# A change to a kernel

A Trainium2 kernel in raw Bass. Each change is traced through the code before it is run; then its result is given, and at the end why.

## The inputs

The reference program's inputs, by name, type and shape:

~~~text
x: float32 [3125, 64]
src: int32 [103125]
dst: int32 [103125]
edge_attr_16: float32 [103125, 16]
edge_attr_64: float32 [103125, 64]
edge_attr_9: float32 [103125, 9]
L0_gnn_W_in: float32 [64, 128]
L0_gnn_b_in: float32 [128]
L0_gnn_eW1: float32 [4, 256, 64]
L0_gnn_eb1: float32 [4, 64]
L0_gnn_eW2: float32 [4, 64, 64]
L0_gnn_eb2: float32 [4, 64]
L0_gnn_nW1: float32 [4, 192, 128]
L0_gnn_nb1: float32 [4, 128]
L0_gnn_nW2: float32 [4, 128, 128]
L0_gnn_nb2: float32 [4, 128]
L0_gnn_W_out: float32 [128, 64]
L0_gnn_b_out: float32 [64]
L1_gnn_Wq: float32 [64, 128]
L1_gnn_Cqk: float32 [64, 9, 128]
L1_gnn_Cv: float32 [64, 9, 128]
L1_gnn_k_w1: float32 [64, 64]
L1_gnn_k_b1: float32 [64]
L1_gnn_k_w2: float32 [64, 128]
L1_gnn_k_b2: float32 [128]
L1_gnn_v_w1: float32 [64, 64]
L1_gnn_v_b1: float32 [64]
L1_gnn_v_w2: float32 [64, 128]
L1_gnn_v_b2: float32 [128]
L1_gnn_W_out: float32 [128, 64]
L1_gnn_W_self: float32 [64, 64]
L1_gnn_gamma: float32 [64]
L1_gnn_beta: float32 [64]
L2_gnn_W1: float32 [144, 64]
L2_gnn_b1: float32 [64]
L2_gnn_W2: float32 [64, 64]
L2_gnn_b2: float32 [64]
L2_gnn_W3: float32 [128, 64]
L2_gnn_b3: float32 [64]
~~~

## The kernel

This version passes the check below. Parts that the changes do not touch are left out, as marked.

~~~python
from contextlib import ExitStack
import concourse.bass as bass
from concourse import mybir
ALU = mybir.AluOpType
ACT = mybir.ActivationFunctionType
AX = mybir.AxisListType
F32 = mybir.dt.float32
BF16 = mybir.dt.bfloat16
I32 = mybir.dt.int32
P = 128
N = 3125
NE = 103125
NB = -(-N // P)
NPAD = NB * P
W = 8
EC = -(-NE // P)
# ... lines 17 to 23 left out
GT = 4
GE = GT * P
PER = {"s": 1, "d": 1}
TILES = {o: groups(PER[o]) * PER[o] for o in "sd"}
G = TILES["d"] // GT
D = 64
HID = 128
LAYERS = 4
AHEAD = 4
CH = 5
CHN = CH * P
HALF = CHN // 2
NCH = NB // CH
BIG = 1.0e30
NOKEY = 255
A, S = 16, 9
H, HD = 8, 16
# ... lines 41 to 43 left out
FD = F_NODE + 1
WD = OKV + FD
CHUNK = -(-TILES["d"] // (2 * (LAYERS - 1) * GT)) * GT
# ... lines 47 to 50 left out
EC8 = -(-EC // W) * W
KQ = 16
# ... lines 53 to 58 stand in the diff
        self.n = 0
    def at(self, ins, by=1):
        self.n += by
        ins.then_inc(self.sem, by)
class Turn:
    def __init__(self, n, unroll, t, j, fixed):
        self.n, self.u, self.t, self.j, self.fixed = n, unroll, t, j, fixed
    def live(self, s):
        return not self.fixed or 0 <= self.t - s < self.n
    def has(self, s, lag):
        return not self.fixed or self.t - s - lag >= 0
    def i(self, s):
        return self.t - s if self.fixed else self.t * self.u + (self.j - s)
    def buf(self, s, n=2):
        return (self.j - s) % n
    def uses(self, s, n=2):
        return (self.t - s) // n + 1 if self.fixed else self.t * (self.u // n) + (self.j - s) // n + 1
def turns(eng, n, depth, lead, body, unroll=2):
# ... lines 77 to 89 left out
def build(nc, x_in, src_in, dst_in, ea16, ea64, ea9, L0_W_in, L0_b_in, L0_eW1, L0_eb1, L0_eW2, L0_eb2, L0_nW1,
# ... lines 91 to 93 left out
    with ExitStack() as ctx:
        signals = {}
        def sig(name):
            if name not in signals:
                signals[name] = Signal(nc, ctx, name)
            return signals[name]
        def sb(name, shape, dt=F32):
            return ctx.enter_context(nc.sbuf_tensor(name, shape, dt))
        def dram(name, shape, dt=F32):
            return nc.dram_tensor(name, shape, dt, kind="Internal").ap()
        PS = ctx.enter_context(nc.psum_tensor("psum", [P, 8 * 512], F32))
        bank = [PS[:, b * 512:(b + 1) * 512] for b in range(8)]
        pe, dve, act, pool, sp = nc.tensor, nc.vector, nc.scalar, nc.gpsimd, nc.sync
        done = sig("dve_step")
        loaded = sig("loaded")
        def join():
            nc.all_engine_barrier()
        def meet():
            nc.multi_engine_barrier([mybir.EngineType.PE, mybir.EngineType.DVE, mybir.EngineType.Activation, mybir.EngineType.SP])
        def step(ins):
            done.at(ins)
            dve.wait_ge(done.sem, done.n)
# ... lines 116 to 121 left out
        ident = sb("ident", [P, P])
        lane = sb("lane", [P, 1])
        node_iota = sb("node_iota", [P, P])
        ones = sb("ones", [P, P])
        before = sb("before", [P, P])
# ... lines 127 to 130 left out
        shT = dram("shT", [S, TILES["d"] * P])
        nodeT = dram("nodeT", [1 + TILES["d"] * P])
# ... lines 133 to 138 stand in the diff
            iota_done.at(pool.iota(lane[:], [[0, 1]], base=0, channel_multiplier=1, allow_small_or_imprecise_dtypes=True))
        def constants_dve():
# ... lines 141 to 151 left out
        def split_bias(row3, parts3, work):
            hi, mid, low, left = work
# ... lines 154 to 160 left out
        slots, keyrow, gidx, key, blk = {}, {}, {}, {}, {}
# ... lines 162 to 167 left out
        xn = sb("xn", [P, NB, D])
        xT = sb("xT", [D, NPAD])
        xc = sb("xc", [P, CH * D])
        xr = dram("xr", [NPAD, D])
        sq = sb("sq", [P, NB, D])
# ... lines 173 to 176 left out
        ptab = sb("ptab", [P, NB * D])
# ... lines 178 to 194 left out
        def tmp(name, shape, dt=F32):
            return pre.enter_context(nc.sbuf_tensor(name, shape, dt))
# ... lines 197 to 212 stand in the diff
        pattern = tmp("pattern", [P, WD])
        tile_ends = tmp("tile_ends", [1, NB], I32)
        table = tmp("table", [P, TILES["s"], 2])
# ... lines 216 to 218 left out
        cnt = tmp("cnt", [P, NB])
        first = tmp("first", [P, NB])
        itot = tmp("itot", [P, NB], I32)
        ngr = tmp("ngr", [P, NB])
        gend = tmp("gend", [P, NB])
        hit = tmp("hit", [P, 7, NB])
# ... lines 225 to 230 stand in the diff
        kvw2 = tmp("kvw2", [P, OKV])
        kvb2r = tmp("kvb2r", [3, OKV])
        kvb2 = tmp("kvb2", [3, OKV], BF16)
        kvb2w = split_work("kvb2w", OKV, tmp)
        hi8, lo8, node8, pos8 = bucket8, pos8, onesw8, rank8
# ... lines 236 to 238 left out
        def ts(name, shape, dt=F32):
            return sorting.enter_context(nc.sbuf_tensor(name, shape, dt))
# ... lines 241 to 451 left out
            def turn(k):
                if k.live(0):
                    if k.has(0, 2):
                        dve.wait_ge(counted.sem, counted.n + k.i(0) - 1)
                    digits_of(k, 0)
# ... lines 457 to 461 left out
            def turn(k):
                if k.live(0):
                    i, j = k.i(0), k.buf(0)
                    pe.wait_ge(digits.sem, digits.n + i + 1)
                    pe.nop(nofuse=True)
                    for t in range(W):
                        ins = pe.matmul(bank[3][:, 0:NB], oh_lo[j][:, t, :], oh_hi[j][:, t, :], start=False, stop=True, skip_group_check=True)
                    ins.then_inc(counted.sem, 1)
# ... lines 470 to 479 left out
            def turn(k):
                if k.live(0):
                    i, j = k.i(0), k.buf(0)
                    if k.has(0, 2):
                        sp.wait_ge(turned_lo.sem, turned_lo.n + i - 1)
                        sp.nop(nofuse=True)
                    sp.dma_start(lo_bc[j][:], lorow[bass.ds(i * (W * P), W * P)].partition_broadcast(P)).then_inc(lo_in[j].sem, 16)
                    if k.has(0, 2):
                        sp.wait_ge(tie_set.sem, tie_set.n + i - 1)
                        sp.nop(nofuse=True)
                    sp.dma_start(node_bc[j][:], noderow[bass.ds(i * (W * P), W * P)].partition_broadcast(P)).then_inc(node_in[j].sem, 16)
# ... lines 491 to 518 left out
            def turn(k):
                if k.live(1):
                    i, j = k.i(1), k.buf(1)
                    act.wait_ge(prefixed.sem, prefixed.n + i + 1)
                    if k.has(1, 2):
                        act.wait_ge(gathered.sem, gathered.n + i - 1)
                    act.copy(snap[j][:], bank[4][:, 0:(W + 1) * NB]).then_inc(snapped.sem, 1)
# ... lines 526 to 791 left out
        def features_sp(g):
# ... lines 793 to 797 left out
            for to, in_ in ((sh_in[j], ea9), (attr_in[j], ea16)):
                for p0, p1 in WHOLE:
                    feats_in[j].at(sp.dma_start(to[p0:p1, :, :].rearrange("p c f -> p (c f)"),
                                                in_[p0 * EC:p1 * EC, :].rearrange("(p c) f -> p c f", c=EC)[:, c0:c0 + FC, :].rearrange("p c f -> p (c f)")), 16)
                if tail > 0:
# ... lines 803 to 808 stand in the diff
            for j in range(2):
# ... lines 810 to 816 left out
        def keys_pe(o, at):
            pe.wait_ge(done.sem, at)
# ... lines 819 to 840 left out
        def factor_pe():
            pe.wait_ge(done.sem, biases_split)
            pe.wait_ge(weights_in.sem, weights_in.n)
# ... lines 844 to 849 stand in the diff
                    pe.wait_ge(e_relu.sem, e_relu.n + i + 1)
# ... lines 851 to 874 left out
        def factor_act():
# ... lines 876 to 878 left out
            def turn(k):
# ... lines 880 to 892 left out
                if k.live(5):
                    i, j = k.i(5), k.buf(5, AHEAD)
                    lo = 2 + 4 * k.buf(5)
# ... lines 896 to 929 left out
        keys_dve("s", keyt)
# ... lines 931 to 938 stand in the diff
            e_loaded[j].n += 16 * sum(loads[j::AHEAD])
# ... lines 940 to 945 left out
        def net_buffers(of):
            stack = ctx.enter_context(ExitStack())
            def nb(name, shape, dt=F32):
                return stack.enter_context(nc.sbuf_tensor(f"{name}_{of}", shape, dt))
# ... lines 950 to 952 left out
        net, gi, gx, msg, h1, pre_s, aggT, ohs = net_buffers("l0")
        chunks = ctx.enter_context(ExitStack())
        chunk = [chunks.enter_context(nc.sbuf_tensor(f"chunk{j}", [P, CHUNK, FD], F32)) for j in range(2)]
        turnedc = [chunks.enter_context(nc.sbuf_tensor(f"turnedc{j}", [GT * FD, CHUNK // GT * P], F32)) for j in range(2)]
        qst_b = chunks.enter_context(nc.sbuf_tensor("qst_b", [P, CH, D], F32))
        def edge_messages(o, local, feature=None, opening={}):
# ... lines 959 to 961 left out
            gi_set, oht_set, oh_set, local_done, pre_done, pre_turned, silu1, second, silu2, summed, added = (sig(x) for x in names)
            keys_in = [sig(f"keys_in{j}") for j in range(2)]
            rows_in = [sig(f"rows_in{j}") for j in range(AHEAD)]
# ... lines 965 to 984 left out
                def turn(k):
                    if k.live(0):
                        i, j = k.i(0), k.buf(0, AHEAD)
                        pool.wait_ge(gi_set.sem, gi_set.n + i + 1)
                        if k.has(0, AHEAD):
                            pool.wait_ge(pre_done.sem, pre_done.n + i - (AHEAD - 1))
                        pool.nop(nofuse=True)
                        for c_ in range(W):
                            pool.indirect_dma_start(gx[j][:, c_, :], None, xr, bass.IndirectOffsetOnAxis(ap=gi[j][:, c_:c_ + 1], axis=0)).then_inc(rows_in[j].sem, 16)
                turns(pool, n, depth, lead, turn, AHEAD)
            def messages_pe():
                def turn(k):
# ... lines 997 to 1023 left out
                    if k.live(4):
# ... lines 1025 to 1030 left out
                        for q in range(GT):
                            ins = pe.matmul(bank[2][:, q * P:(q + 1) * P], h1[:, q * P:(q + 1) * P], w2[:], start=False, stop=True,
                                            skip_group_check=True)
# ... lines 1034 to 1046 left out
            def messages_act():
                def turn(k):
# ... lines 1049 to 1056 left out
                    if feature and k.live(3):
# ... lines 1058 to 1061 left out
                        act.copy(feT[:], bank[4][0:4 * FD, 0:2 * P]).then_inc(fe_kept.sem, 1)
                    if k.live(4):
                        i, j = k.i(4), k.buf(4)
                        act.wait_ge(second.sem, second.n + i + 1)
                        if k.has(4, 2):
                            act.wait_ge(summed.sem, summed.n + i - 1)
                        act.activation(msg[j][:], bank[2][:, :], ACT.Silu).then_inc(silu2.sem, 1)
# ... lines 1069 to 1074 stand in the diff
                            dve.wait_ge(rows_in[j].sem, rows_in[j].n + (k.uses(0, AHEAD) - 1) * (16 * W))
                        dve.tensor_copy(gi[j][:], gidx[o][:, bass.ds(i * W, W)]).then_inc(gi_set.sem, 1)
                    if k.live(3):
                        i, j = k.i(3), k.buf(3)
                        dve.wait_ge(keys_in[j].sem, keys_in[j].n + k.uses(3) * 16)
                        if k.has(3, 1):
                            dve.wait_ge(local_done.sem, local_done.n + i)
                        dve.tensor_scalar(oht[:], kr[j][:], lane[:, 0:1], None, ALU.is_equal).then_inc(oht_set.sem, 1)
                    if k.live(5):
                        i, j = k.i(5), k.buf(5)
                        if k.has(5, 2):
                            dve.wait_ge(summed.sem, summed.n + i - 1)
# ... lines 1087 to 1111 left out
            part_added = sig("part_added")
# ... lines 1113 to 1137 left out
        def blocks_of(eng, o, i, tiles=W):
            ng = tiles // PER[o]
            return nc.values_load_multi_w_load_instructions(
                blk[o][0:1, bass.ds(i * ng, ng)], engines=[eng.engine], min_val=0, max_val=NB - 1,
                skip_runtime_bounds_check_because="each counts those of the NB - 1 inner block ends that lie at or before its group")[1]
# ... lines 1143 to 1344 left out
        def features_out_sp(l):
            sp.wait_ge(chunk_kept.sem, chunk_kept.n)
            sp.nop(nofuse=True)
            for h in range(2):
                t0, w = chunk_part(l, h)
                to = shT[:, t0 * P:(t0 + w) * P].rearrange("s (g t e) -> s t g e", t=GT, e=P)
                rows_out.at(sp.dma_start(slot_rows[:, t0 * FD:(t0 + w) * FD], chunk[h][:, 0:w, :].rearrange("p t r -> p (t r)")), 16)
                to_n = nodeT[1 + t0 * P:1 + (t0 + w) * P].rearrange("(a g t e) -> a t g e", a=1, t=GT, e=P)
                for t in range(GT):
                    features_out.at(sp.dma_start(to_n[:, t, :, :], turnedc[h][t * FD + F_NODE:t * FD + F_NODE + 1, 0:w // GT * P].rearrange("s (g e) -> s g e", e=P)), 16)
                    features_out.at(sp.dma_start(to[:, t, :, :], turnedc[h][t * FD + F_SH:t * FD + F_SH + S, 0:w // GT * P].rearrange("s (g e) -> s g e", e=P)), 16)
# ... lines 1356 to 1361 stand in the diff
            layer(l)
        chunks.close()
# ... lines 1364 to 1366 left out
        def t1(name, shape, dt=F32):
            return ctx1.enter_context(nc.sbuf_tensor(name, shape, dt))
# ... lines 1369 to 1399 left out
        def weights2_sp():
# ... lines 1401 to 1405 left out
            for k in range(2):
                loaded.at(sp.dma_start(w2[k * D:(k + 1) * D, k * D:(k + 1) * D], L2_W2), 16)
            loaded.at(sp.dma_start(b2r[:], L2_b2.partition_broadcast(3)), 16)
# ... lines 1409 to 1420 stand in the diff
        sp.wait_ge(loaded.sem, loaded.n)
        sp.wait_ge(features_out.sem, features_out.n)
        sp.wait_ge(rows_out.sem, rows_out.n)
        sp.nop(nofuse=True)
# ... lines 1425 to 1506 left out
        depth1, lead1 = 4, 7
# ... lines 1508 to 1510 left out
        def logits_sp():
            def turn(k):
                if k.live(0):
                    i, j = k.i(0), k.buf(0)
                    upto(sp, "oht1_set", k, 0, 2)
                    sp.nop(nofuse=True)
                    sp.dma_start(kr[j][:, 0:GE], keyrow["d"][bass.ds(i * GE, GE)].partition_broadcast(P)).then_inc(keys_in1[j].sem, 16)
                    upto(sp, "xa_set", k, 0, 2)
                    sp.nop(nofuse=True)
                    for s_ in range(S - 1):
                        sp.dma_start(shb[j][s_ % 2 * D:(s_ % 2 + 1) * D, s_ // 2, :],
                                     shT[s_:s_ + 1, bass.ds(i * GE, GE)].rearrange("a n -> (a n)").partition_broadcast(D)).then_inc(feat_in1[j].sem, 16)
            turns(sp, G, depth1, lead1, turn, AHEAD)
        def logits_pool():
            def turn(k):
                if k.live(0):
                    i, j, r = k.i(0), k.buf(0), k.buf(0, AHEAD)
                    upto(pool, "gi1_set", k, 0)
                    upto(pool, "turned1", k, 0, AHEAD)
                    upto(pool, "gx_read", k, 0, AHEAD)
# ... lines 1531 to 1537 stand in the diff
                    j, p = k.buf(3), t // 2
# ... lines 1539 to 1666 left out
        for j in range(2):
            keys_in1[j].n += 16 * (G // 2)
            wrows_in[j].n += 16 * (G // 2)
            feat_in1[j].n += 16 * (S - 1) * (G // 2)
# ... lines 1671 to 1677 stand in the diff
            return loop3.enter_context(nc.sbuf_tensor(name, shape, dt))
# ... lines 1679 to 1760 left out
        def exp_act():
            act.wait_ge(less_set.sem, less_set.n + MQ // 4)
            for c in range(4):
                part_ = attall[:, c * TILES["d"] * H // 4:(c + 1) * TILES["d"] * H // 4]
# ... lines 1765 to 1784 left out
        exp_act()
# ... lines 1786 to 1792 stand in the diff
        dve.memset(acc_odd[:], 0.0)
        loop2 = ExitStack()
        def t3(name, shape, dt=F32):
            return loop2.enter_context(nc.sbuf_tensor(name, shape, dt))
        v_in = [t3(f"v_in{j}", [P, W, H * HD]) for j in range(AHEAD)]
        msg1 = [t3(f"amsg{j}", [P, W, AW]) for j in range(2)]
# ... lines 1799 to 1805 stand in the diff
        acc_set = sig("part_added")
# ... lines 1807 to 1811 left out
        def sums_sp():
            def turn(k):
                if k.live(0):
                    i, r = k.i(0), k.buf(0, AHEAD)
                    upto(sp, "msg_set", k, 0, AHEAD)
                    sp.nop(nofuse=True)
                    sp.dma_start(v_in[r][:].rearrange("p t f -> p (t f)"), vtab[:, bass.ds(i * (W * H * HD), W * H * HD)]).then_inc(v_here[r].sem, 16)
            turns(sp, G2, depth2, lead2, turn, AHEAD)
        def sums_pe():
            def turn(k):
                if k.live(2):
                    i, j = k.i(2), k.buf(2)
                    upto(pe, "oh1_set", k, 2)
                    upto(pe, "msg_set", k, 2)
                    upto(pe, "exs", k, 2)
                    if k.has(2, 2):
                        pe.wait_ge(acc_set.sem, acc_set.n + (i - 1) * W)
                    pe.nop(nofuse=True)
                    for t in range(W):
                        ins = pe.matmul(psum_of(j, t), ohs2[j][:, t, :], msg1[j][:, t, :], start=True, stop=True)
                    ins.then_inc(s1["summed1"].sem, 1)
            turns(pe, G2, depth2, lead2, turn, AHEAD)
        def sums_act():
            def turn(k):
                if k.live(1):
                    i, j = k.i(1), k.buf(1)
                    upto(act, "summed1", k, 1, 2)
                    act.nop(nofuse=True)
                    act.copy(msg1[j][:, :, 0:H * (HD + 1)].rearrange("p t (h d) -> p t h d", h=H)[:, :, :, HD],
                             attall[:, bass.ds(i * (W * H), W * H)].rearrange("p (t h) -> p t h", h=H)).then_inc(s1["exs"].sem, 1)
# ... lines 1842 to 1872 left out
            s1[x].n += G2
# ... lines 1874 to 1880 stand in the diff
        upd, updT = hcur, z1T
# ... lines 1882 to 1919 left out
        def update1_act():
            for i in range(NCH):
# ... lines 1922 to 1924 left out
                act.copy(updT[:], PS[:, 0:CHN]).then_inc(evicted.sem, 1)
        update1_dve()
        update1_pe()
# ... lines 1928 to 1934 stand in the diff
        by_f = "p b f -> p f b"
        all_summed = sig("all_summed")
        step(dve.tensor_reduce(part[:], att_o[:].rearrange(by_f), AX.X, ALU.add))
        pe.wait_ge(done.sem, done.n)
# ... lines 1939 to 1945 left out
        pe.wait_ge(done.sem, done.n)
# ... lines 1947 to 1959 left out
        net, gi, gx, msg, h1, pre_s, aggT, ohs = net_buffers("l2")
        fe = [sb(f"fe{j}", [P, W * FD]) for j in range(2)]
        feT = sb("feT", [4 * FD, 2 * P])
# ... lines 1963 to 1974 stand in the diff
            sd_done.at(act.activation(dinv[:], dinv[:], ACT.Sqrt))
# ... lines 1976 to 1978 left out
        def gather_p_features(i):
            bl = blocks_of(pe, "d", i)
            for c_ in range(2):
                for half in range(2):
                    at = (2 * c_ + half) * P
                    pe.matmul(bank[0][:, at:at + P], feT[:, c_ * P:(c_ + 1) * P], w1e[half],
                              start=at == 0, stop=True, skip_group_check=True)
            for t in range(W):
# ... lines 1987 to 1993 stand in the diff
            def bias(i):
                dve.wait_ge(product.sem, product.n + i + 1)
                dve.tensor_tensor(qs[i % 2][:], bank[i % 2][:, 0:CH * D].rearrange("p (b f) -> p b f", f=D),
                                  b3[:].unsqueeze(1).broadcast_to([P, CH, D]), ALU.add).then_inc(biased.sem, 1)
# ... lines 1998 to 2021 left out
        update2_act()
# ... lines 2023 to 2106 stand in the diff
        result.at(sp.dma_start(out[(NB - 1) * P:N, :], xn[0:N - (NB - 1) * P, NB - 1, :]), 16)
        sp.wait_ge(result.sem, result.n)
        sp.nop(nofuse=True)
# ... lines 2110 to 2130 left out
~~~

## The check

Each version is built for the chip and then run in the instruction-level simulator with its race detector on. The run must end, and the outputs must be finite and agree with the reference within bounds. A version can fail by a data race, a semaphore race, a deadlock, NaN or inf, wrong values, a read of memory that it has not written, or a refusal by the build. The simulator fills memory that was never written with NaN and refuses most reads of bytes that still belong to an earlier tile.

## Change 1, to the kernel above

~~~diff
--- before.py
+++ after.py
@@ -53,6 +53,15 @@
 MQ = TILES["d"] // KQ
 LQ = MQ * P
 assert MQ * KQ == TILES["d"] and KQ * H == P
+TW = TILES["s"]
+PT = (NE + NB * NB * (P - 1)) // P
+PT = -(-PT // W) * W
+NG16 = TW // (2 * W)
+EMPTY = float(NOKEY * P + P - 1)
+COUNT_AT, RANK_AT = 46, 120
+LAG = 10
+SIDE = 2
+assert NG16 * 2 * W == TW
 class Signal:
     def __init__(self, nc, ctx, name):
         self.sem = ctx.enter_context(nc.semaphore("s_" + name))
@@ -133,6 +142,9 @@
         lorow = dram("lorow", [EC8 * P], BF16)
         noderow = dram("noderow", [EC8 * P])
         xr2 = dram("xr2", [NPAD, XW])
+        pair_slots = dram("pair_slots", [PT * P, 1])
+        pair_blk = dram("pair_blk", [PT])
+        pair_row = sb("pair_row", [P, TW], I32)
         iota_done = sig("iota")
         def constants_pool():
             iota_done.at(pool.iota(node_iota[:], [[1, P]], base=0, channel_multiplier=0, allow_small_or_imprecise_dtypes=True))
@@ -197,16 +209,18 @@
         NG = EC // FC
         src = tmp("src", [P, EC], I32)
         dst = tmp("dst", [P, EC], I32)
-        bucket8 = tmp("bucket", [P, EC8])
+        bucket8 = tmp("bucket", [P, TW])
         bucket = bucket8[:, 0:EC]
-        member = tmp("member", [P, EC])
-        onesw8 = tmp("onesw", [P, EC8])
+        member_w = tmp("member", [P, TW])
+        member = member_w[:, 0:EC]
+        onesw8 = tmp("onesw", [P, TW])
         onesw = onesw8[:, 0:EC]
-        rank8 = tmp("rank", [P, EC8])
+        rank8 = tmp("rank", [P, TW])
         rank = rank8[:, 0:EC]
-        pos8 = tmp("pos", [P, EC8])
+        pos8 = tmp("pos", [P, TW])
         pos = pos8[:, 0:EC]
-        ibuf = tmp("ibuf", [P, EC], I32)
+        ibuf_w = tmp("ibuf", [P, TW], I32)
+        ibuf = ibuf_w[:, 0:EC]
         row = {o: tmp(f"row_{o}", [P, EC], I32) for o in "sd"}
         rec_s = tmp("rec_s", [P, EC, 2])
         low_d = tmp("low_d", [P, EC], I32)
@@ -225,6 +239,8 @@
         gb = tmp("gb", [P, 7])
         gcol = tmp("gcol", [P, 7])
         keyt = tmp("keyt", [P, 8 * P], BF16)
+        before_b = tmp("before_b", [P, P], BF16)
+        ones_b = tmp("ones_b", [P, 1], BF16)
         EW = 4
         kvw1 = tmp("kvw1", [D, 2 * D])
         kvb1 = tmp("kvb1", [P, 1])
@@ -803,6 +819,173 @@
                     feats_in[j].at(sp.dma_start(
                         to[P - 1:P, 0:tail, :].rearrange("a c f -> a (c f)"),
                         in_[(P - 1) * EC + c0:(P - 1) * EC + c0 + tail, :].rearrange("(a c) f -> a (c f)", a=1)), 16)
+        hot_set, pair_step, diag_set, pair_picked = sig("hot_set"), sig("pair_step"), sig("diag_set"), sig("pair_picked")
+        pair_counted, pair_sums, pair_ranked, pair_out = sig("pair_counted"), sig("pair_sums"), sig("pair_ranked"), sig("pair_out")
+        hot_room = sq[:].rearrange("p b f -> p (b f)")
+        rec_flat, table_flat = rec_s[:].rearrange("p c r -> p (c r)"), table[:].rearrange("p t r -> p (t r)")
+        tile_no, upto_tile, prod = rec_flat[0:NB, 0:PT], table_flat[0:NB, 0:PT], table_flat[:, 0:2 * W * NB]
+        tile_blk, of_tile, sums_t = node8[0:NB, :], rank8[0:NB, :], member_w[0:NB, :]
+        pair_base = lo8[0:NB, :]
+        base_T, pair_ends = hit[0:NB, 0, :], hit[0:NB, 1, :]
+        spread_ps = PS[0:NB, 4 * 512:4 * 512 + TW]
+        def hot(u, n):
+            lo = u % (16 // n) * n * W * NB // 2
+            return hot_room[:, lo:lo + n * W * NB // 2].bitcast(BF16).rearrange("p (t b) -> p t b", b=NB)
+        def diag(u):
+            lo = u % 6 * 2 * W * NB
+            return rec_flat[0:NB, lo:lo + 2 * W * NB] if u % 6 < 4 else table_flat[0:NB, lo - 6 * W * NB:lo - 4 * W * NB]
+        def pairs_step(ins):
+            pair_step.at(ins)
+            dve.wait_ge(pair_step.sem, pair_step.n)
+        def pairs_dve(i):
+            if i == COUNT_AT - 1:
+                step(dve.tensor_scalar(ibuf_w[:], gidx["s"][:], 7, None, ALU.logical_shift_right))
+                dve.tensor_copy(before_b[:], before[:])
+                dve.memset(ones_b[:], 1.0)
+                dve.tensor_copy(rank8[0:1, :], blk["s"][0:1, 0:TW])
+                step(dve.tensor_scalar(member_w[:], key["s"][:], float(NOKEY), float(P), ALU.is_ge, ALU.mult))
+                step(dve.tensor_tensor(hi8[:], member_w[:], ibuf_w[:], ALU.add))
+            u = i - COUNT_AT
+            if 0 <= u < NG16 // 2:
+                if u >= 4:
+                    dve.wait_ge(pair_counted.sem, u - 3)
+                hot_set.at(dve.tensor_tensor(hot(u, 4), node_iota[:, 0:NB].unsqueeze(1).broadcast_to([P, 4 * W, NB]),
+                                             hi8[:, u * 4 * W:(u + 1) * 4 * W].unsqueeze(2).broadcast_to([P, 4 * W, NB]), ALU.is_equal))
+            if i == 76:
+                dve.wait_ge(pair_counted.sem, NG16 // 2)
+                pairs_step(dve.tensor_copy(sums_t, spread_ps))
+            if i == 82:
+                dve.wait_ge(pair_sums.sem, 1)
+                step(dve.tensor_copy(tile_blk, spread_ps))
+                dve.tensor_scalar(of_tile, tile_blk, lane[0:NB, 0:1], None, ALU.is_equal)
+                dve.memset(table_flat[0:NB, TW:TW + 1], 0.0)
+                step(dve.tensor_tensor(table_flat[0:NB, TW + 1:2 * TW], tile_blk[:, 1:TW], tile_blk[:, 0:TW - 1], ALU.is_equal))
+            if i == 83:
+                step(dve.tensor_tensor_scan(pair_base, table_flat[0:NB, TW:2 * TW], sums_t, 0.0, ALU.mult, ALU.add))
+                step(dve.tensor_tensor(pair_base, pair_base, sums_t, ALU.subtract))
+            if 84 <= i < 93:
+                for b in range((i - 84) * 3, min((i - 83) * 3, NB)):
+                    step(dve.scalar_tensor_tensor(table_flat[0:NB, 0:TW], tile_blk, float(b), sums_t, ALU.is_equal, ALU.mult,
+                                                  accum_out=cnt[0:NB, b:b + 1]))
+            if i == 93:
+                step(dve.tensor_scalar(itot[0:NB, :], cnt[0:NB, :], float(P - 1), None, ALU.add))
+                step(dve.tensor_scalar(itot[0:NB, :], itot[0:NB, :], 7, None, ALU.logical_shift_right))
+                step(dve.tensor_copy(ngr[0:NB, :], itot[0:NB, :]))
+                step(dve.tensor_tensor_scan(gend[0:NB, :], ones[0:NB, 0:NB], ngr[0:NB, :], 0.0, ALU.mult, ALU.add))
+                pairs_step(dve.tensor_tensor(first[0:NB, :], gend[0:NB, :], ngr[0:NB, :], ALU.subtract))
+            if i == 98:
+                step(dve.memset(upto_tile, 1.0))
+                step(dve.tensor_tensor_scan(tile_no, upto_tile, upto_tile, -1.0, ALU.mult, ALU.add))
+            if i == 99:
+                dve.wait_ge(pair_sums.sem, 2)
+                step(dve.tensor_copy(gb[0:NB, 0:1], bank[4][0:NB, 0:1]))
+                step(dve.tensor_scalar(first[0:NB, :], first[0:NB, :], gb[0:NB, 0:1], None, ALU.add))
+                step(dve.tensor_tensor(pair_ends, first[0:NB, :], ngr[0:NB, :], ALU.add))
+                pairs_step(dve.tensor_scalar(first[0:NB, :], first[0:NB, :], float(P), None, ALU.mult))
+            if i == 105:
+                dve.wait_ge(pair_sums.sem, 3)
+                pairs_step(dve.tensor_copy(base_T, bank[4][0:NB, 32:32 + NB]))
+            if i == 111:
+                dve.wait_ge(pair_sums.sem, 4)
+                pairs_step(dve.tensor_tensor(pair_base, pair_base, spread_ps, ALU.add))
+            if i == 100:
+                step(dve.tensor_scalar(upto_tile, tile_no, pair_ends[:, 0:1], None, ALU.is_ge))
+            if 100 <= i < 113:
+                for b in range(max(2 * (i - 100), 1), min(2 * (i - 99), NB)):
+                    step(dve.scalar_tensor_tensor(upto_tile, tile_no, pair_ends[:, b:b + 1], upto_tile, ALU.is_ge, ALU.add))
+            if i == 113:
+                step(dve.tensor_scalar(tile_no, upto_tile, float(NB), None, ALU.is_ge))
+                pairs_step(dve.scalar_tensor_tensor(upto_tile, tile_no, float(1024 - NB), upto_tile, ALU.mult, ALU.add))
+            if i == 119:
+                dve.wait_ge(pair_sums.sem, 5)
+                dve.tensor_scalar(member_w[0:1, 0:512], bank[4][0:1, :], float((NB - 1) * 1025), None, ALU.min)
+                pairs_step(dve.tensor_scalar(node8[0:1, 0:512], bank[5][0:1, :], float((NB - 1) * 1025), None, ALU.min))
+            if i == 124:
+                dve.wait_ge(pair_sums.sem, 6)
+                pairs_step(dve.tensor_scalar(rank8[0:1, 0:PT - 1024], bank[4][0:1, 0:PT - 1024], float((NB - 1) * 1025), None, ALU.min))
+            u = i - RANK_AT - 8
+            if 0 <= u < NG16:
+                dve.wait_ge(pair_ranked.sem, u + 1)
+                step(dve.tensor_tensor(prod.rearrange("p (t b) -> p t b", b=NB), bank[4 + u % 2][:, 0:2 * W * NB].rearrange("p (t b) -> p t b", b=NB),
+                                       hot(u, 2), ALU.mult))
+                pair_picked.at(dve.tensor_reduce(hi8[:, u * 2 * W:(u + 1) * 2 * W], prod.rearrange("p (t b) -> p t b", b=NB), AX.X, ALU.add))
+                dve.wait_ge(pair_picked.sem, pair_picked.n)
+            u = i - RANK_AT
+            if 0 <= u < NG16:
+                hot_set.at(dve.tensor_tensor(hot(u, 2), node_iota[:, 0:NB].unsqueeze(1).broadcast_to([P, 2 * W, NB]),
+                                             hi8[:, u * 2 * W:(u + 1) * 2 * W].unsqueeze(2).broadcast_to([P, 2 * W, NB]), ALU.is_equal))
+                if u >= 6:
+                    dve.wait_ge(pair_ranked.sem, u - 5)
+                diag_set.at(dve.tensor_tensor(diag(u).rearrange("p (t b) -> p t b", b=NB), ident[0:NB, 0:NB].unsqueeze(1).broadcast_to([NB, 2 * W, NB]),
+                                              pair_base[:, u * 2 * W:(u + 1) * 2 * W].unsqueeze(2).broadcast_to([NB, 2 * W, NB]), ALU.mult))
+            if i == RANK_AT + 8 + NG16:
+                step(dve.tensor_copy(ibuf_w[:], hi8[:]))
+                step(dve.tensor_scalar(pair_row[:], ibuf_w[:], P - 1, None, ALU.bitwise_and))
+                step(dve.tensor_scalar(ibuf_w[:], ibuf_w[:], 7, None, ALU.logical_shift_right))
+            if i == RANK_AT + 9 + NG16:
+                step(dve.scalar_tensor_tensor(lo8[:], pair_row[:], float(PT), ibuf_w[:], ALU.mult, ALU.add))
+                step(dve.tensor_scalar(hi8[:], key["s"][:], float(NOKEY), float(2 * PT * P), ALU.is_ge, ALU.mult))
+                step(dve.tensor_tensor(pair_row[:], lo8[:], hi8[:], ALU.add))
+                pairs_step(dve.memset(rec_flat[:, 0:PT], EMPTY))
+        def pairs_pe(t):
+            u = t - COUNT_AT - LAG
+            if 0 <= u < NG16 // 2:
+                pe.wait_ge(hot_set.sem, u + 1)
+                pe.nop(nofuse=True)
+                for k in range(4 * W):
+                    c = u * 4 * W + k
+                    ins = pe.matmul(spread_ps[:, c:c + 1], hot(u, 4)[:, k, :], ones_b[:], start=True, stop=True, skip_group_check=True)
+                pair_counted.at(ins)
+            if t == 76 + LAG:
+                pe.wait_ge(pair_step.sem, 1)
+                pe.nop(nofuse=True)
+                for lo, hi in ((0, 512), (512, TW)):
+                    ins = pe.matmul(spread_ps[:, lo:hi], ones[0:1, 0:NB], rank8[0:1, lo:hi], start=True, stop=True)
+                pair_sums.at(ins)
+            if t == 93 + LAG:
+                pe.wait_ge(pair_step.sem, 2)
+                pe.nop(nofuse=True)
+                pair_sums.at(pe.matmul(bank[4][0:NB, 0:1], before[0:NB, 0:NB], gend[0:NB, NB - 1:NB], start=True, stop=True))
+            if t == 99 + LAG:
+                pe.wait_ge(pair_step.sem, 3)
+                pe.nop(nofuse=True)
+                pair_sums.at(pe.transpose(bank[4][0:NB, 32:32 + NB], first[0:NB, :], ident[0:NB, 0:NB]))
+            if t == 105 + LAG:
+                pe.wait_ge(pair_step.sem, 4)
+                pe.nop(nofuse=True)
+                for lo, hi in ((0, 512), (512, TW)):
+                    ins = pe.matmul(spread_ps[:, lo:hi], base_T, of_tile[:, lo:hi], start=True, stop=True)
+                pair_sums.at(ins)
+            if t == 113 + LAG:
+                pe.wait_ge(pair_step.sem, 6)
+                pe.nop(nofuse=True)
+                for h in range(2):
+                    ins = pe.matmul(bank[4 + h][0:1, :], ones[0:NB, 0:1], upto_tile[:, h * 512:(h + 1) * 512], start=True, stop=True)
+                pair_sums.at(ins)
+            if t == 119 + LAG:
+                pe.wait_ge(pair_step.sem, 7)
+                pe.nop(nofuse=True)
+                pair_sums.at(pe.matmul(bank[4][0:1, 0:PT - 1024], ones[0:NB, 0:1], upto_tile[:, 1024:PT], start=True, stop=True))
+            u = t - RANK_AT - LAG
+            if 0 <= u < NG16:
+                pe.wait_ge(hot_set.sem, NG16 // 2 + u + 1)
+                pe.wait_ge(diag_set.sem, u + 1)
+                pe.wait_ge(pair_step.sem, 8)
+                if u >= 2:
+                    pe.wait_ge(pair_picked.sem, u - 1)
+                pe.nop(nofuse=True)
+                to = bank[4 + u % 2][:, 0:2 * W * NB]
+                pe.matmul(to, before_b[:], hot(u, 2).rearrange("p t b -> p (t b)"), start=True, stop=True, skip_group_check=True)
+                pair_ranked.at(pe.matmul(to, ones[0:NB, :], diag(u), start=False, stop=True, skip_group_check=True))
+        def pairs_sp():
+            sp.wait_ge(pair_step.sem, 8)
+            sp.nop(nofuse=True)
+            for lo, from_ in ((0, member_w), (512, node8), (1024, rank8)):
+                w = min(512, PT - lo)
+                pair_out.at(sp.dma_start(pair_blk[lo:lo + w].rearrange("(a n) -> a n", a=1), from_[0:1, 0:w]), 16)
+            sp.wait_ge(pair_step.sem, 9)
+            sp.nop(nofuse=True)
+            pair_out.at(sp.dma_start(pair_slots.rearrange("(p t) r -> p (t r)", p=P), rec_flat[:, 0:PT]), 16)
         whole, left = TILES["s"] // P, TILES["s"] % P
         table_in, keys_turned, keys_copied, keys_out = sig("table_in"), sig("keys_turned"), sig("keys_copied"), sig("keys_out")
         def table_s_sp():
@@ -844,6 +1027,7 @@
             def turn(k):
                 if k.t == keys_at:
                     keys_pe("s", table_kept)
+                pairs_pe(k.t)
                 if k.live(5):
                     i, j = k.i(5), k.buf(5)
                     lo = 2 + 4 * j
@@ -931,8 +1115,10 @@
         keys_sp("s", keyt)
         for g in range(8, NG):
             features_sp(g)
+        pairs_sp()
         for i in range(records_at, nf):
             records_dve(i)
+            pairs_dve(i)
         for x in namesf:
             sig(x).n += nf
         for j in range(AHEAD):
@@ -1069,6 +1255,8 @@
                 turns(act, n, depth, lead, turn, AHEAD)
             def messages_dve():
                 def turn(k):
+                    if k.fixed and k.t == 7 and "dve" in opening:
+                        opening["dve"]()
                     if k.live(0):
                         i, j = k.i(0), k.buf(0, AHEAD)
                         if k.has(0, AHEAD):
@@ -1356,6 +1544,7 @@
         def scatters_end():
             for j in range(AHEAD):
                 sp.wait_ge(e_gone[j].sem, e_gone[j].n)
+            sp.wait_ge(pair_out.sem, pair_out.n)
             sp.nop(nofuse=True)
         scatters_end()
         for l in range(LAYERS):
@@ -1409,12 +1598,25 @@
             loaded.at(sp.dma_start(w3a, L2_W3[0:D, :]), 16)
             loaded.at(sp.dma_start(w3b, L2_W3[D:2 * D, :]), 16)
             loaded.at(sp.dma_start(b3[:], rows(L2_b3)), 16)
+        pair_set, pair_gone = sig("pair_set"), [sig(f"pair_gone{j}") for j in range(2)]
+        def pair_values_dve():
+            step(dve.tensor_scalar(gidx["s"][:], gidx["s"][:], P - 1, None, ALU.bitwise_and))
+            pair_set.at(dve.scalar_tensor_tensor(key["s"][:], key["s"][:], float(P), gidx["s"][:], ALU.mult, ALU.add))
+        def pair_scatter_pool(c):
+            j = c // W % 2
+            if c % W == 0 and c >= 2 * W:
+                pool.wait_ge(pair_gone[j].sem, pair_gone[j].n)
+                pool.nop(nofuse=True)
+            pair_gone[j].at(pool.indirect_dma_start(
+                pair_slots, bass.IndirectOffsetOnAxis(ap=pair_row[:, c:c + 1], axis=0), key["s"][:, c:c + 1], None,
+                bounds_check=PT * P - 1, oob_is_err=False), 16)
         weights1_act()
         weights1_sp()
         keyt_d = kr[0]
         keys_pe("d", done.n)
         layernorm(xn)
         x_rows_sp()
+        pair_values_dve()
         keys_dve("d", keyt_d)
         keys_sp("d", keyt_d)
         transpose_nodes(xn, xT)
@@ -1531,7 +1733,12 @@
                     pool.nop(nofuse=True)
                     for t in range(GT):
                         pool.indirect_dma_start(gx2[r][:, t, :], None, xr2, bass.IndirectOffsetOnAxis(ap=gi1[j][:, t:t + 1], axis=0)).then_inc(rows_in1[r].sem, 16)
-            turns(pool, G, depth1, lead1, turn, AHEAD)
+                    for c in range(SIDE * i, SIDE * (i + 1)):
+                        pair_scatter_pool(c)
+            pool.wait_ge(pair_set.sem, pair_set.n)
+            turns(pool, G, depth1, G + depth1, turn, AHEAD)
+            for c in range(SIDE * G, TW):
+                pair_scatter_pool(c)
         def logits_pe():
             def main_x(k, t):
                 if k.live(3):
@@ -1671,7 +1878,7 @@
             v_out[j].n += 16 * (G // 2)
             sp.wait_ge(v_out[j].sem, v_out[j].n)
             sp.nop(nofuse=True)
-        join()
+        meet()
         loop1.close()
         loop3 = ExitStack()
         def t4(name, shape, dt=F32):
@@ -1786,7 +1993,7 @@
         for x in (rows_turned1, rows_kept1, back_turned, less_set):
             x.n += MQ // 4
         ex_set.n += 4
-        join()
+        meet()
         loop3.close()
         acc, acc_odd = t1("acc", [P, NB * AW]), t1("acc_odd", [P, NB * AW])
         dve.memset(acc[:], 0.0)
@@ -1799,7 +2006,7 @@
         ohs2 = [oh, t3("oh_c", [P, W, P])]
         for j in range(2):
             dve.memset(msg1[j][:], 1.0)
-        join()
+        meet()
         G2 = TILES["d"] // W
         names2 = ["oh1_set", "msg_set", "exs", "summed1"]
         s1 = {x: sig(x) for x in names2}
@@ -1874,7 +2081,7 @@
         acc_set.n += G2 * W
         for j in range(AHEAD):
             v_here[j].n += 16 * len(range(j, G2, AHEAD))
-        join()
+        meet()
         loop2.close()
         att_o = t1("att_o", [P, NB, D])
         den = t1("den", [P, CH * H])
@@ -1928,7 +2135,7 @@
         update1_act()
         for x in (upd_set, turned, evicted, copied, product):
             x.n += NCH
-        join()
+        meet()
         part = t1("part", [P, D])
         mu = t1("mu", [P, D])
         across = [P, NB, D]
@@ -1963,12 +2170,22 @@
         qst_c = sb("qst_c", [P, CH, D])
         dinv = sb("dinv", [P, NB])
         some = sb("some", [P, NB])
-        conv = sb("conv", [P, NB * D])
+        pair_val = sb("pair_val", [P, PT])
+        pair_int = sb("pair_int", [P, PT], I32)
+        pair_from, pair_to = sb("pair_from", [P, PT]), sb("pair_to", [P, PT])
+        blk_val = sb("blk_val", [1, PT])
+        blk_int = sb("blk_int", [1, PT], I32)
+        blk_from, blk_to = sb("blk_from", [1, PT], I32), sb("blk_to", [1, PT], I32)
+        x_parts = sb("x_parts", [P, 3, NB * D], BF16)
+        from_hot = [sb(f"from_hot{j}", [P, W, P], BF16) for j in range(2)]
+        to_hot = [sb(f"to_hot{j}", [P, W, P], BF16) for j in range(2)]
+        links = [sb(f"links{j}", [P, W, P], BF16) for j in range(2)]
+        zero_b = sb("zero_b", [1, 512], BF16)
         step(dve.memset(aggT[:], 0.0))
         transpose_nodes(xn, xT)
         node_products(xT, w1n)
         def degrees():
-            dve.memset(conv[:], 0.0)
+            dve.memset(zero_b[:], 0.0)
             dve.tensor_scalar(some[:], deg[:], 0.0, None, ALU.is_gt)
             var_done.at(dve.tensor_scalar(dinv[:], deg[:], 1.0, None, ALU.max))
             act.wait_ge(var_done.sem, var_done.n)
@@ -1987,7 +2204,29 @@
                 ins = pe.matmul(bank[0][:, t * D:(t + 1) * D], oht[:, t * P:(t + 1) * P],
                                 ptab[:, bass.ds(bl[t // PER["d"]] * D, D)], start=False, stop=True, skip_group_check=True)
             return ins
-        edge_messages("d", gather_p_features, feature=True, opening={"chunk": degrees})
+        pair_in = sig("pair_in")
+        def pairs_in_sp():
+            for j in range(2):
+                sp.wait_ge(pair_gone[j].sem, pair_gone[j].n)
+            sp.nop(nofuse=True)
+            pair_in.at(sp.dma_start(pair_val[:], pair_slots.rearrange("(p t) r -> p (t r)", p=P)), 16)
+            pair_in.at(sp.dma_start(blk_val[:], pair_blk.rearrange("(a n) -> a n", a=1)), 16)
+        def pairs_split_dve():
+            dve.wait_ge(pair_in.sem, pair_in.n)
+            for val, whole_, high, low in ((pair_val, pair_int, pair_from, pair_to), (blk_val, blk_int, blk_from, blk_to)):
+                bits = 7 if val is pair_val else 10
+                step(dve.tensor_copy(whole_[:], val[:]))
+                if bits == 7:
+                    step(dve.tensor_scalar(pair_val[:].bitcast(I32), whole_[:], bits, None, ALU.logical_shift_right))
+                    step(dve.tensor_copy(high[:], pair_val[:].bitcast(I32)))
+                    step(dve.tensor_scalar(whole_[:], whole_[:], P - 1, None, ALU.bitwise_and))
+                    step(dve.tensor_copy(low[:], whole_[:]))
+                else:
+                    step(dve.tensor_scalar(high[:], whole_[:], 1023, None, ALU.bitwise_and))
+                    step(dve.tensor_scalar(low[:], whole_[:], bits, None, ALU.logical_shift_right))
+                    step(dve.tensor_scalar(high[:], high[:], D, None, ALU.mult))
+                    step(dve.tensor_scalar(low[:], low[:], D, None, ALU.mult))
+        edge_messages("d", gather_p_features, feature=True, opening={"chunk": degrees, "sp": pairs_in_sp, "dve": pairs_split_dve})
         biased, silu_done = sig("biased"), sig("silu_done")
         qs = [qst, qst_c]
         def update2_dve():
@@ -2023,84 +2262,87 @@
         for x in (product, biased, silu_done):
             x.n += NCH
         layernorm(xn)
-        cv3 = conv[:].rearrange("p (b f) -> p b f", f=D)
+        cv3 = PS[:, 0:NB * D].rearrange("p (b f) -> p b f", f=D)
         dinv_b = dinv[:].unsqueeze(2).broadcast_to([P, NB, D])
-        step(dve.tensor_tensor(sq[:], xn[:], dinv_b, ALU.mult))
-        sp.wait_ge(done.sem, done.n)
-        sp.nop(nofuse=True)
-        loaded.at(sp.dma_start(xr.rearrange("(b p) f -> p b f", p=P), sq[:]), 16)
-        sp.wait_ge(loaded.sem, loaded.n)
-        sp.nop(nofuse=True)
-        join()
-        n3 = TILES["d"] // W
-        names3 = ("gi_set", "oh_set", "summed", "added")
-        gi_set, oh_set, summed, added = (sig(x) for x in names3)
-        tile_added = sig("part_added")
-        rows_in3 = [sig(f"rows_in{j}") for j in range(AHEAD)]
-        def conv_pool():
-            def turn(k):
-                if k.live(0):
-                    i, j = k.i(0), k.buf(0, AHEAD)
-                    pool.wait_ge(gi_set.sem, gi_set.n + i + 1)
-                    if k.has(0, AHEAD):
-                        pool.wait_ge(summed.sem, summed.n + i - (AHEAD - 1))
-                    pool.nop(nofuse=True)
-                    for c_ in range(W):
-                        pool.indirect_dma_start(gx[j][:, c_, :], None, xr, bass.IndirectOffsetOnAxis(ap=gi[j][:, c_:c_ + 1], axis=0)).then_inc(rows_in3[j].sem, 16)
-            turns(pool, n3, 4, 6, turn, AHEAD)
-        def conv_pe():
-            def turn(k):
-                if k.live(3):
-                    i, j, b = k.i(3), k.buf(3, AHEAD), k.buf(3)
-                    pe.wait_ge(oh_set.sem, oh_set.n + i + 1)
-                    pe.wait_ge(rows_in3[j].sem, rows_in3[j].n + k.uses(3, AHEAD) * (16 * W))
-                    if k.has(3, 2):
-                        pe.wait_ge(added.sem, added.n + i - 1)
-                    pe.nop(nofuse=True)
-                    for t in range(W):
-                        ins = pe.matmul(bank[b][:, t * D:(t + 1) * D], ohs[b][:, t, :], gx[j][:, t, :], start=True, stop=True)
-                    ins.then_inc(summed.sem, 1)
-            turns(pe, n3, 4, 6, turn, AHEAD)
+        meet()
+        n3 = PT // W
+        names3 = ("from_set", "to_set", "linked", "link_kept", "applied")
+        from_set, to_set, linked, link_kept, applied = (sig(x) for x in names3)
+        parts_set = sig("parts_set")
+        depth3, lead3 = 3, 4
+        def conv_parts_dve():
+            flat = "p b f -> p (b f)"
+            left = ptab[:]
+            step(dve.tensor_tensor(sq[:], xn[:], dinv_b, ALU.mult))
+            step(dve.tensor_copy(x_parts[:, 0, :], sq[:].rearrange(flat)))
+            step(dve.tensor_tensor(left, sq[:].rearrange(flat), x_parts[:, 0, :], ALU.subtract))
+            step(dve.tensor_copy(x_parts[:, 1, :], left))
+            parts_set.at(dve.tensor_tensor(x_parts[:, 2, :], left, x_parts[:, 1, :], ALU.subtract))
         def conv_dve():
             def turn(k):
                 if k.live(0):
-                    i, j = k.i(0), k.buf(0, AHEAD)
-                    if k.has(0, AHEAD):
-                        dve.wait_ge(rows_in3[j].sem, rows_in3[j].n + (k.uses(0, AHEAD) - 1) * (16 * W))
-                    dve.tensor_copy(gi[j][:], gidx["d"][:, bass.ds(i * W, W)]).then_inc(gi_set.sem, 1)
+                    i, j = k.i(0), k.buf(0)
+                    if k.has(0, 2):
+                        dve.wait_ge(linked.sem, linked.n + i - 1)
+                    dve.tensor_tensor(
+                        from_hot[j][:], node_iota[:].unsqueeze(1).broadcast_to([P, W, P]),
+                        pair_from[:, bass.ds(i * W, W)].unsqueeze(2).broadcast_to([P, W, P]), ALU.is_equal).then_inc(from_set.sem, 1)
+                    dve.tensor_tensor(
+                        to_hot[j][:], node_iota[:].unsqueeze(1).broadcast_to([P, W, P]),
+                        pair_to[:, bass.ds(i * W, W)].unsqueeze(2).broadcast_to([P, W, P]), ALU.is_equal).then_inc(to_set.sem, 1)
+            turns(dve, n3, depth3, lead3, turn)
+        def conv_pe():
+            for b in range(4):
+                pe.matmul(bank[b][:, :], zero_b[0:1, 0:P], zero_b[:], start=True, stop=True, skip_group_check=True)
+            pe.wait_ge(parts_set.sem, parts_set.n)
+            def blocks(row_, i):
+                return nc.values_load_multi_w_load_instructions(
+                    row_[0:1, bass.ds(i * W, W)], engines=[pe.engine], min_val=0, max_val=(NB - 1) * D,
+                    skip_runtime_bounds_check_because="a tile's blocks are clamped to the last block")[1]
+            def turn(k):
+                if k.live(1):
+                    i, j = k.i(1), k.buf(1)
+                    pe.wait_ge(from_set.sem, from_set.n + i + 1)
+                    pe.wait_ge(to_set.sem, to_set.n + i + 1)
+                    if k.has(1, 2):
+                        pe.wait_ge(link_kept.sem, link_kept.n + i - 1)
+                    pe.nop(nofuse=True)
+                    for t in range(W):
+                        at = (4 + 2 * j) * 512 + t * P
+                        ins = pe.matmul(PS[:, at:at + P], from_hot[j][:, t, :], to_hot[j][:, t, :], start=True, stop=True)
+                    ins.then_inc(linked.sem, 1)
                 if k.live(3):
-                    i, b = k.i(3), k.buf(3)
-                    if k.has(3, 2):
-                        dve.wait_ge(summed.sem, summed.n + i - 1)
-                    dve.tensor_tensor(
-                        ohs[b][:], node_iota[:].unsqueeze(1).broadcast_to([P, W, P]),
-                        key["d"][:, bass.ds(i * W, W)].unsqueeze(2).broadcast_to([P, W, P]), ALU.is_equal).then_inc(oh_set.sem, 1)
-                if k.live(4):
-                    i, j = k.i(4), k.buf(4)
-                    dve.wait_ge(summed.sem, summed.n + i + 1)
-                    if k.has(4, 1):
-                        dve.wait_ge(added.sem, added.n + i)
-                    dve.nop(nofuse=True)
-                    for t, b in enumerate(blocks_of(dve, "d", i)):
-                        a = conv[:, bass.ds(b * D, D)]
-                        ins = dve.tensor_tensor(a, a, bank[j][:, t * D:(t + 1) * D], ALU.add)
-                        if t < W - 1:
-                            ins.then_inc(tile_added.sem, 1)
-                            dve.wait_ge(tile_added.sem, tile_added.n + i * (W - 1) + (t + 1))
-                            dve.nop(nofuse=True)
-                    ins.then_inc(added.sem, 1)
-            turns(dve, n3, 4, 6, turn, AHEAD)
-        conv_pool()
+                    i, j = k.i(3), k.buf(3)
+                    pe.wait_ge(link_kept.sem, link_kept.n + i + 1)
+                    pe.nop(nofuse=True)
+                    of, to = blocks(blk_from, i), blocks(blk_to, i)
+                    for t in range(W):
+                        for part_ in range(3):
+                            ins = pe.matmul(PS[:, bass.ds(to[t], D)], links[j][:, t, :], x_parts[:, part_, bass.ds(of[t], D)],
+                                            start=False, stop=True, skip_group_check=True)
+                    ins.then_inc(applied.sem, 1)
+            turns(pe, n3, depth3, lead3, turn)
+        def conv_act():
+            def turn(k):
+                if k.live(2):
+                    i, j = k.i(2), k.buf(2)
+                    act.wait_ge(linked.sem, linked.n + i + 1)
+                    if k.has(2, 2):
+                        act.wait_ge(applied.sem, applied.n + i - 1)
+                    at = (4 + 2 * j) * 512
+                    act.copy(links[j][:, 0:GT, :], PS[:, at:at + 512].rearrange("p (t e) -> p t e", e=P))
+                    act.copy(links[j][:, GT:W, :], PS[:, at + 512:at + 1024].rearrange("p (t e) -> p t e", e=P)).then_inc(link_kept.sem, 1)
+            turns(act, n3, depth3, lead3, turn)
+        conv_parts_dve()
+        conv_dve()
         conv_pe()
-        conv_dve()
+        conv_act()
         for x in names3:
             sig(x).n += n3
-        tile_added.n += n3 * (W - 1)
-        for j in range(AHEAD):
-            rows_in3[j].n += 16 * W * len(range(j, n3, AHEAD))
-        join()
-        step(dve.tensor_tensor(cv3, cv3, dinv_b, ALU.mult))
-        step(dve.tensor_tensor(xn[:], xn[:], cv3, ALU.add))
+        dve.wait_ge(applied.sem, applied.n)
+        cv_sb = sq[:]
+        step(dve.tensor_tensor(cv_sb, cv3, dinv_b, ALU.mult))
+        step(dve.tensor_tensor(xn[:], xn[:], cv_sb, ALU.add))
         layernorm(xn)
         result = sig("keys_out")
         result.at(sp.dma_start(out[0:(NB - 1) * P, :].rearrange("(b p) f -> p b f", p=P), xn[:, 0:NB - 1, :]), 16)
~~~

### Trace

1. Hunks in order.
 - Constants: TW, PT, NG16, EMPTY, COUNT_AT, RANK_AT, LAG, SIDE.
 - DRAM `pair_slots`, `pair_blk`; SBUF `pair_row`.
 - Sort buffers widened from EC or EC8 to TW; new `before_b`, `ones_b`.
 - `pairs_dve`, `pairs_pe`, `pairs_sp`: they reuse `sq`, `rec_s`, `table`, the sort buffers, and banks 4 and 5.
 - Hooks: `pairs_pe(k.t)`, `pairs_dve(i)`, `pairs_sp()`, an opening "dve" at turn 7, and a wait on `pair_out`.
 - Attention: `pair_values_dve`, `pair_scatter_pool`, and an unrolled Pool loop.
 - Five `join()` calls become `meet()`.
 - L2: new buffers, `pairs_in_sp`, `pairs_split_dve`, and a convolution rebuilt with PE in banks 0-7.

2. Sizes. EC = 806. PT starts as (103125 + 625*127)//128 = 1425 and rounds to 1432. `groups` is left out, but about 830 tiles rounded to 16 gives TW = 832, so NG16 = 52, n3 = 179, G = 208. `rec_flat` holds 1612 floats and `table_flat` 1664; both cover PT. `spread_ps` spans 832 columns in banks 4 and 5, and each matmul is cut at 512.

3. Aliases. `diag(u)` takes `rec_flat` 0..1600 for u%6 < 4, and `table_flat` 400..800 and 800..1200 otherwise; `prod` is `table_flat` 0..400. Could diag 4 at i=124 overwrite `upto_tile`, which PE still reads? In that same call `dve.wait_ge(pair_sums.sem, 6)` comes first, and sum 6 is PE's last read of `upto_tile`. `rank8[0:1]` is rewritten at i=124 over `of_tile`, whose last reader is sum 4, awaited at i=111. `member_w` and `node8` row 0 are rewritten at i=119, after their last reads at i=92.

4. Hot buffers. With n=4 there are four buffers of 400 floats in `sq` (1600 floats), and u=4 waits for `pair_counted` 1. With n=2 there are eight of 200. `hot(8)` is written at i=128, after the product of u=0 in that call, and that product followed `pair_ranked` 1. Both orders close.

5. Does DVE at i wait on PE at a later turn that needs DVE at i+1? The `pair_step` marks are i = 76, 93, 99, 105, 111, 113, 119, 124, 181 as 1..9. PE sums are at t = 86, 103, 109, 115, 123, 129. DVE i=82 waits for t=86, where the shown PE stage 5 handles tile 81. i=99 waits for 103, 105 for 109, 111 for 115, 119 for 123, 124 for 129, and 128+u for 130+u. At t=129 stage 5 handles tile 124, and `records_dve(124)` is already issued before `pairs_dve(124)`. In the other direction PE t=130+u needs diag u from i=120+u. PE's counts t=56..81 need hot sets from i=46..71. No cycle shows. Whether `records_at` is at most 45 and nf above 181 lies in left-out lines.

6. PSUM of this phase. The PE rewrites of bank 4 or 5 for the sums and the first two rank steps each follow a `pair_step` made after DVE's last read: sum 5 waits for 6, sum 6 for 7, rank for 8. In the rank loop `pair_picked` u-1 guards the bank of u-2, and DVE reads the other bank meanwhile. Shown factor stages use `lo = 2 + 4 * j`; whether another stage uses banks 4 and 5 is in lines left out.

7. Ranking meaning. `before_b` with `hot` gives the exclusive count per destination block, and `ones` with `diag` adds `pair_base`. The second matmul has start=False after a start=True over the same columns, so it adds, as the Trainium skill's PSUM page states. The row becomes lane*PT + tile, matching `"(p t) r -> p (t r)"`. Empty slots get at least 2*PT*P = 366592, beyond the bounds check, and below 2^24.

8. Block code. Partitions are destination blocks, inner index source blocks. A finished row gives 25 + 999 = 1024, so the sum is 1024*dst + src, clamped to 24*1025. The split gives `blk_from` = low ten bits and `blk_to` = high bits, both times D. Right way round.

9. Scatter. `pair_slots` is filled with EMPTY (from-key 255, which matches no lane), and SP waits `pair_out` in `scatters_end`. `pair_set` orders the rewritten `key["s"]`, at most 127*128+127 = 16383, before Pool reads it. It needs an F32 `key`; the allocation is left out, though the comparison with F32 `node_iota` fits one. Groups of eight on two semaphores always wait for the full count. 2*208 = 416 columns go inside the loop and 416 after it.

10. `meet()` lets Pool run on. Does Pool touch freed memory? Its loop1 gathers were consumed before the barrier, through `rows_in1`; later scatters read only `pair_row` and `key["s"]`, which outlive the loops as far as printed. SP waits both `pair_gone` before reading `pair_slots`.

11. `pairs_split_dve` needs turn 7 to be fixed and `opening["sp"]` to be called before it is emitted. Lead and the "sp" hook are in left-out lines; nothing printed contradicts them. Each step in the split waits for the one before, and shift and mask outputs are I32.

12. Convolution buffers. from_hot/to_hot of tile i wait for `linked` i-1, thus tile i-2 is read. PE's banks 4+2j and 5+2j wait for `link_kept` i-1. ACT's `links[j]` waits for `applied` i-1. Trip i=0 has no waits; i=2 needs each count at 1; i=178 needs 177. ACT's two copies signal on the second, and ACT is strict FIFO per the Trainium skill's tensor engine page. PE's reads need link_kept i+1.

13. Accumulators. `cv3` has 1600 columns in banks 0-3. Zero matmuls with start=True cover all four banks, setting the bits, and later matmuls add with start=False. Each 64-column block lies within one bank, since 512/64 = 8. Banks 0-3 are not touched by ACT or DVE until `dve.wait_ge(applied.sem, applied.n)`, after `x.n += n3`. `zero_b` is set in `degrees`, before `meet()`.

14. Operands and numbers. Link = from_hot.T @ to_hot gives [from, to], so applying it gives [to, D]. Counts up to 128 are exact in BF16. Three BF16 parts restore about 24 bits. `parts_set` follows stepped operations, and PE waits for it before tile 0. `sq` is overwritten with `cv_sb` only after its readers on the same DVE queue, each stepped. The last operation has one PSUM input.

15. n3 = 179 is odd with unroll 2; `turns` is left out, but other counts use `len(range(j, ..., AHEAD))`, so general remainders look handled. Space: the L2 buffers add about 8*5728 + 9600 + 12288 + 1024 − 6400 bytes, roughly 61 KiB; the total cannot be formed from printed lines.

16. Forecast: no printed line yields a fault. The riskiest new access is PE's register-addressed accumulation into banks 0-3, closed by the zero matmuls and the `applied` wait. Remaining risk is unseen: SBUF space, and bank 4 and 5 use in the factor stage. A pass is expected.

Verdict before the run: it passes the check (chance of passing: 67 in 100).

### Result

The version passed the check. It also gave the right result on a Trainium2 chip.

## Why change 1 passed

A near version failed with a semaphore race:

~~~text
SemaphoreRace: Pool (I-40444) waits for semaphore $198 s_pair_gone0 >= 3296, which can be met by Pool (I-40335) (incremented it to 3296) and also by Pool (I-40437) (incremented it to 3408): on hardware the wait may pass after either.
~~~

From that version to this one:

~~~diff
--- before.py
+++ after.py
@@ -1604,7 +1604,7 @@
             pair_set.at(dve.scalar_tensor_tensor(key["s"][:], key["s"][:], float(P), gidx["s"][:], ALU.mult, ALU.add))
         def pair_scatter_pool(c):
-            j = c % 2
-            if c >= 16:
-                pool.wait_ge(pair_gone[j].sem, 16 * (c // 2 - 7))
+            j = c // W % 2
+            if c % W == 0 and c >= 2 * W:
+                pool.wait_ge(pair_gone[j].sem, pair_gone[j].n)
                 pool.nop(nofuse=True)
             pair_gone[j].at(pool.indirect_dma_start(
~~~

The likeliest break was the throttle on the new Pool scatters. A DMA adds 16 to its semaphore in parts, so a wait for a middle value can be met by a later DMA still in flight; the Trainium skill's DMA page says this of DMAs sharing a semaphore.

The near version used `j = c % 2` and waited for `16 * (c // 2 - 7)`. At c = 426 semaphore 0 has had 213 scatters issued, 16 * 213 = 3408, while the wait asks for 16 * 206 = 3296. Seven later scatters may count towards it. The message gives exactly these numbers: `>= 3296`, met by I-40335, or by I-40437, which reaches 3408.

Here `j = c // W % 2` gives eight columns in a row to one semaphore, and `c % W == 0 and c >= 2 * W` waits for `pair_gone[j].n`, everything issued on it so far. At c = 16 that is 128, the sum of columns 0 to 7; only the full count meets it. `pairs_in_sp` also waits for both full counts. The rule comes from the message and the DMA page. The near version on a chip: not run.

The trace in hindsight. The forecast was right. Step 9 decided it, with the full-count wait, but did not ask what a middle count would do; step 16 instead ranked the PSUM accumulation as riskiest.

Step 9, "at most 127*128+127 = 16383", is false: empty slots carry key `NOKEY`, so the value reaches 255*128 = 32640, still exact in F32 and dropped by the bounds check. Also step 9, "always wait for the full count": the groups starting at c = 0 and c = 8 wait for nothing.

Steps 2 (TW = 832), 5, 6, 9 (`key` dtype), 11, 15 and 16 leaned on left-out lines or guesses. The pass settles the doubts on space, the turn-7 hook, the odd n3 and the factor stage's banks for this program.

To carry over. When many DMAs share a completion semaphore, check that each wait asks for everything issued on it so far, or that the increments it leaves out are ordered after those it counts; a wait for less, with later DMAs in flight that are not so ordered, can be met by the wrong ones.
